# A change to a kernel

A Trainium2 kernel in raw Bass. Each change is traced through the code before it is run; then its result is given, and at the end why.

## The inputs

From the reference program:

~~~python
kernel_name = 'mk_adaln_ffn_d2_seqx_r8_1f5007'
~~~

The reference program's inputs, by name, type and shape:

~~~text
x: float32 [64, 32, 512]
cond_128: float32 [64, 128]
fside_S_0: float32 [32]
L0_cond_weight: float32 [32, 8, 9]
L0_cond_c_weight: float32 [32, 128]
L0_ffn_weight: float32 [512, 512]
L1_cond_W0: float32 [128, 128]
L1_cond_b0: float32 [128]
L1_cond_W1: float32 [128, 128]
L1_cond_b1: float32 [128]
L1_cond_W2: float32 [128, 8]
L1_cond_b2: float32 [8]
L1_cond_weight: float32 [8, 32, 32, 1]
L1_cond_bias_k: float32 [8, 32]
L1_ffn_kernel: bool [512, 512]
L1_ffn_scale: float32 []
~~~

## The kernel

This version passes the check below.

~~~python
from contextlib import ExitStack
import concourse.bass as bass
from concourse import mybir
P = 128
F32 = mybir.dt.float32
F32R = mybir.dt.float32r
F16 = mybir.dt.float16
U8 = mybir.dt.uint8
ALU = mybir.AluOpType
ACT = mybir.ActivationFunctionType
AX_X = mybir.AxisListType.X
QMAX = 127.0
HALF_BIAS = 1536.0
ROUND = 1.5 * 2.0 ** 23 + 0x6600
TINY = 1.2e-38
def adaln_ffn(nc, x, cond, fside, conv_w, cond_w, ffn0_w, w0, b0, w1, b1, w2, b2, mix_w, mix_b,
              ffn1_w, ffn1_scale, out):
    B, C, L = x.shape
    D = cond.shape[1]
    _, CG, TAPS = conv_w.shape
    G = C // CG
    NK = w2.shape[1]
    NB = P // C
    NT = B // NB
    LC = L // P
    PAD = TAPS // 2
    SH = 2
    MS = (TAPS + 1) // SH
    CH = C // 2
    GH = G // 2
    NR = P // (CH * SH)
    HL = L // SH
    XW = L + 2 * PAD
    OL = P // C
    OH = C // OL
    NQ = B * C // 512
    NX = 2
    NX1 = 6
    NH = 3
    WARM = (11, 2, 2)
    assert D == P and CH * SH == C and NR == 4 and MS * SH == TAPS + 1 and NT == 16 and NQ == 4
    x_rows = x.rearrange("b c l -> (b c) l")
    out_rows = out.rearrange("b c l -> (b c) l")
    with ExitStack() as ctx:
        def sb(name, shape, dt=F32):
            return ctx.enter_context(nc.sbuf_tensor(name, shape, dt))
        def sem(name):
            return ctx.enter_context(nc.semaphore(name))
        ident = sb("ident", [P, P])
        ident_h = sb("ident_h", [P, P], F16)
        ones = sb("ones", [P, P])
        ones_r = sb("ones_r", [2, P], F32R)
        ones_h = sb("ones_h", [P, 512], F16)
        half_col = sb("half_col", [P, 1])
        table_col = sb("table_col", [P, 2])
        group_mask = sb("group_mask", [C, G])
        row_mask = sb("row_mask", [P, 2 * NR])
        low_high = sb("low_high", [P, 2])
        ident_p = sb("ident_p", [P, P], F16)
        conv_raw = sb("conv_raw", [C, CG, TAPS])
        conv_spread = sb("conv_spread", [C, MS, SH, G, CG, SH])
        conv_st = sb("conv_st", [P, MS, CH, SH])
        fside_row = sb("fside_row", [1, C])
        fside_rep = sb("fside_rep", [1, 2, NB, CH, SH])
        bias_col = sb("bias_col", [P, 2, NT])
        cond_raw = sb("cond_raw", [B, D])
        cond_w_raw = sb("cond_w_raw", [C, D])
        cond_T = sb("cond_T", [D, B])
        cond_wT = sb("cond_wT", [D, 2, NB, CH, SH])
        q_raw = sb("q_raw", [P, LC, L])
        q_round = sb("q_round", [P, LC, L])
        q_max = sb("q_max", [P, 3, LC])
        q_inv = sb("q_inv", [P, LC])
        wq = sb("wq", [P, LC, L], F16)
        w_scale = sb("w_scale", [P, L])
        sign_raw = sb("sign_raw", [P, LC, L], U8)
        sign = sb("sign", [P, LC, L], F32R)
        scale_col = sb("scale_col", [P, 1])
        w0_sb = sb("w0_sb", [D, P])
        w1_sb = sb("w1_sb", [P, P])
        w2_sb = sb("w2_sb", [P, NK])
        b0_col = sb("b0_col", [P, 1])
        b1_col = sb("b1_col", [P, 1])
        b2_rows = sb("b2_rows", [B, NK])
        mixk = sb("mixk", [NK, C, C])
        mixb = sb("mixb", [NK, C])
        hid = sb("hid", [P, 2, B])
        att = sb("att", [B, 3, NK])
        att_s = sb("att_s", [B, 4])
        att_T = sb("att_T", [NK, B])
        aggb = sb("aggb", [B, 2, C], F32R)
        aggb_row = sb("aggb_row", [2, B * C], F32R)
        aggb_bc = sb("aggb_bc", [P, NT, P])
        mix = sb("mix", [P, NT, P])
        agg_sb = sb("agg_sb", [2 * C, OH * B])
        xs = sb("xs", [P, NX, 2, NB, XW])
        ysb = sb("ysb", [P, 4, 2, HL])
        row_max = sb("row_max", [P, 2, 2, 2])
        row_swap = sb("row_swap", [P, 2, 2, 2])
        row_both = sb("row_both", [P, 2, 2, 2])
        c_scale = sb("c_scale", [P, 2, 2, 2])
        c_inv = sb("c_inv", [P, 2, 2, 2])
        n_scale = sb("n_scale", [P, 2, 2, 2])
        n_high = sb("n_high", [P, 2, 2])
        a_scale = sb("a_scale", [P, NT])
        rounded = sb("rounded", [P, 4, 2, HL])
        xq = sb("xq", [P, 2, 4 * P], F16)
        xr = sb("xr", [P, 4, L])
        delta = sb("delta", [P, 2, L], F16)
        x1 = sb("x1", [P, NX1, L])
        z = sb("z", [P, 2, L])
        z_hi = sb("z_hi", [P, NH, L], F32R)
        z_lo = sb("z_lo", [P, NH, L], F32R)
        res = sb("res", [P, 4, L])
        ps = ctx.enter_context(nc.psum_tensor("ps", [P, 8, 512], F32))
        Y = [ps[:, r, :] for r in range(NR)]
        TURN, ACC, Z, FIN = ps[:, 4, :], ps[:, 5, :], ps[:, 6, :], ps[:, 7, :]
        SMALL = Z
        QTURN = [TURN, ACC, TURN, ACC]
        SPREAD = [Z, FIN, FIN, FIN]
        LAST = [TURN, ACC]
        WSC = Z
        warm_set = sem("warm_set"); pads_set = sem("pads_set"); consts_set = sem("consts_set")
        ident_part = sem("ident_part"); ident_ready = sem("ident_ready"); ident_h_ready = sem("ident_h_ready")
        mask_part = sem("mask_part"); mask_ready = sem("mask_ready"); gelu_table = sem("gelu_table")
        rowm_part = sem("rowm_part"); rowm_ready = sem("rowm_ready"); low_high_ready = sem("low_high_ready")
        mix_zeroed = sem("mix_zeroed"); sign_ready = sem("sign_ready"); spread_zeroed = sem("spread_zeroed")
        cond_in = sem("cond_in"); cond_w_in = sem("cond_w_in"); conv_in = sem("conv_in"); fside_in = sem("fside_in")
        q_in = [sem(f"q_in{a}") for a in range(LC)]
        sign_in = sem("sign_in"); scale_in = sem("scale_in")
        w0_in = sem("w0_in"); b0_in = sem("b0_in"); w1_in = sem("w1_in"); b1_in = sem("b1_in")
        w2_in = sem("w2_in"); b2_in = sem("b2_in"); mixk_in = sem("mixk_in"); mixb_in = sem("mixb_in")
        cond_turned = sem("cond_turned"); cond_copied = sem("cond_copied")
        spread_ready = sem("spread_ready"); conv_turned = sem("conv_turned"); conv_copied = sem("conv_copied")
        ctx_ready = sem("ctx_ready"); fside_copied = sem("fside_copied"); bias_copied = sem("bias_copied")
        h_mm = sem("h_mm"); h_ready = sem("h_ready")
        logits_mm = sem("logits_mm"); soft_step = sem("soft_step"); exp_ready = sem("exp_ready"); exp_table = sem("exp_table")
        att_ready = sem("att_ready"); att_turned = sem("att_turned"); att_copied = sem("att_copied")
        aggb_mm = sem("aggb_mm"); aggb_hi = sem("aggb_hi"); aggb_lo = sem("aggb_lo"); aggb_rows = sem("aggb_rows")
        agg_mm = sem("agg_mm"); agg_copied = sem("agg_copied"); agg_in = sem("agg_in"); agg_own = sem("agg_own"); agg_spread = sem("agg_spread"); bc_mm = sem("bc_mm"); bc_copied = sem("bc_copied")
        q_maxima = sem("q_maxima"); q_scales = sem("q_scales"); q_floored = sem("q_floored")
        q_inverted = sem("q_inverted"); q_rounded = sem("q_rounded"); q_turned = sem("q_turned")
        wq_ready = sem("wq_ready"); wsc_mm = sem("wsc_mm"); wsc_ready = sem("wsc_ready")
        x_in = [[[sem(f"x_in{s}{q}{h}") for h in range(2)] for q in range(2)] for s in range(NX)]
        xr_in = [sem(f"xr_in{s}") for s in range(4)]
        stored = [sem(f"stored{s}") for s in range(4)]
        conv_done = sem("conv_done"); y_ready = sem("y_ready"); max_done = sem("max_done")
        swap_done = sem("swap_done"); both_done = sem("both_done"); cscale_done = sem("cscale_done")
        cinv_done = sem("cinv_done"); nscale_done = sem("nscale_done"); nhigh_done = sem("nhigh_done")
        ascale_done = sem("ascale_done"); quant_done = sem("quant_done"); turn_done = sem("turn_done")
        xq_ready = sem("xq_ready"); ffn0_done = sem("ffn0_done"); delta_ready = sem("delta_ready")
        x1_ready = sem("x1_ready"); mix_done = sem("mix_done"); z_ready = sem("z_ready")
        hi_ready = sem("hi_ready"); lo_ready = sem("lo_ready"); ffn1_done = sem("ffn1_done")
        res_ready = sem("res_ready")
        def need(eng, s, value):
            if value > 0:
                eng.wait_ge(s, value)
        def slot(t):
            return t // 4 % NX
        def mix_block(b, ol):
            return mix[C * b:C * (b + 1), :, C * b + ol:C * (b + 1):OL]
        def agg_block(b, ol, src=FIN):
            return src[C * ol:C * (ol + 1), :].rearrange("p (o t b) -> p b t o", o=OH, b=NB)[:, b]
        def load_shift(eng, t, s):
            q, h = t // 2 % 2, t % 2
            eng.dma_start(xs[64 * h + s:64 * (h + 1):SH, slot(t), q, :, PAD - s:PAD - s + L],
                          x[NB * t:NB * (t + 1)].rearrange("b c l -> c b l")).then_inc(x_in[slot(t)][q][h], 16)
        block = ctx.enter_context(nc.Block())
        @block.sync
        def _(sp):
            def load_x(t, s):
                need(sp, conv_done, t // 2 - 2 * NX + 1)
                load_shift(sp, t, s)
            def load_rows(t):
                need(sp, x1_ready, t - 3)
                sp.dma_start(xr[:, t % 4, :], x_rows[P * t:P * (t + 1), :]).then_inc(xr_in[t % 4], 16)
            def store_half(t, h):
                half = slice(HL * h, HL * (h + 1))
                sp.wait_ge(res_ready, t + 1 + h)
                sp.dma_start(out_rows[P * t:P * (t + 1), half], res[:, t % 4, half]).then_inc(stored[t % 4], 16)
            def store(t):
                sp.wait_ge(res_ready, t + 1)
                sp.dma_start(out_rows[P * t:P * (t + 1), :], res[:, t % 4, :]).then_inc(stored[t % 4], 16)
            def load_q(a):
                sp.dma_start(q_raw[:, a, :], ffn0_w[P * a:P * (a + 1), :]).then_inc(q_in[a], 16)
            sp.dma_start(conv_raw[:], conv_w).then_inc(conv_in, 16)
            sp.dma_start(w0_sb[:], w0).then_inc(w0_in, 16)
            sp.wait_ge(pads_set, 2)
            load_x(0, 0)
            load_x(0, 1)
            load_x(1, 0)
            load_x(1, 1)
            sp.wait_ge(x_in[0][0][0], 32)
            load_q(0)
            load_q(1)
            sp.wait_ge(x_in[0][0][1], 32)
            load_q(2)
            load_q(3)
            load_x(2, 0)
            sp.wait_ge(q_in[1], 16)
            load_x(2, 1)
            load_x(3, 0)
            sp.wait_ge(q_in[3], 16)
            load_x(3, 1)
            load_x(4, 0)
            sp.wait_ge(x_in[0][1][0], 32)
            load_x(4, 1)
            load_x(5, 0)
            sp.wait_ge(x_in[0][1][1], 32)
            load_x(5, 1)
            load_rows(0)
            load_rows(1)
            sp.wait_ge(x_in[1][0][0], 32)
            sp.dma_start(sign_raw[:], ffn1_w.rearrange("(a p) f -> p a f", p=P)).then_inc(sign_in, 16)
            sp.dma_start(scale_col[:], ffn1_scale.partition_broadcast(P)).then_inc(scale_in, 16)
            load_rows(2)
            sp.wait_ge(x_in[1][0][1], 32)
            load_rows(3)
            load_x(6, 0)
            load_x(6, 1)
            sp.wait_ge(xr_in[2], 16)
            load_x(7, 0)
            load_x(7, 1)
            sp.wait_ge(x_in[1][1][0], 32)
            load_x(8, 0)
            load_x(8, 1)
            sp.wait_ge(x_in[1][1][1], 32)
            load_x(9, 0)
            load_x(9, 1)
            for t in range(4, NT + 5):
                if t < NT:
                    load_rows(t)
                if t + 6 < NT:
                    load_x(t + 6, 0)
                    load_x(t + 6, 1)
                if 0 <= t - 5 < NT - 1:
                    store(t - 5)
            store_half(NT - 1, 0)
            store_half(NT - 1, 1)
            for s in range(4):
                sp.wait_ge(stored[s], 16 * (NT // 4) + (16 if s == 3 else 0))
        @block.tensor
        def _(pe):
            def warm(n, out):
                for _ in range(n):
                    pe.matmul(out, ones_h[:, 0:P], ones_h[:, 0:out.shape[-1]], start=True, stop=True)
            def hidden1():
                pe.wait_ge(w0_in, 16)
                pe.matmul(SMALL[:, 0:B], w0_sb[:], cond_T[:, 0:B], start=True, stop=True).then_inc(h_mm, 1)
            def hidden2():
                pe.wait_ge(h_ready, 1)
                pe.wait_ge(w1_in, 16)
                pe.matmul(SMALL[:, B:2 * B], w1_sb[:], hid[:, 0, :], start=True, stop=True).then_inc(h_mm, 1)
            def logits():
                pe.wait_ge(h_ready, 2)
                pe.wait_ge(w2_in, 16)
                pe.matmul(SMALL[0:B, 2 * B:2 * B + NK], hid[:, 1, :], w2_sb[:], start=True, stop=True)\
                  .then_inc(logits_mm, 1)
            def ffn0_weights(a):
                pe.wait_ge(q_rounded, a + 1)
                need(pe, wq_ready, a - 1)
                for ih in range(2):
                    for p in range(2):
                        first = 4 * P * ih + 2 * p
                        mm = pe.transpose(QTURN[a].bitcast(F16)[:, P * (2 * ih + p):P * (2 * ih + p + 1)],
                                          q_round[:, a, :].bitcast(F16)[:, first:first + 4 * P - 3:4], ident_h[:])
                mm.then_inc(q_turned, 1)
            def ffn0_scales():
                pe.wait_ge(q_scales, 2)
                pe.wait_ge(aggb_lo, 1)
                for a in range(LC):
                    mm = pe.matmul(WSC[:, P * a:P * (a + 1)],
                                   q_max[:, 1, a:a + 1].to_broadcast([P, P]), ident[:],
                                   start=True, stop=True)
                mm.then_inc(wsc_mm, 1)
            def attention():
                pe.wait_ge(att_ready, 1)
                pe.transpose(SMALL[0:NK, 3 * B:4 * B], att[:, 2, :], ident[0:B, 0:B]).then_inc(att_turned, 1)
            def mixing_bias():
                pe.wait_ge(att_copied, 1)
                pe.wait_ge(mixb_in, 16)
                pe.matmul(SMALL[0:B, 4 * B:4 * B + C], att_T[:], mixb[:], start=True, stop=True).then_inc(aggb_mm, 1)
            def mixing_weights(hs):
                pe.wait_ge(mixk_in, 16)
                for h in hs:
                    mm = pe.matmul(FIN[:, B * h:B * (h + 1)],
                                   mixk[:, OL * h:OL * (h + 1), :].rearrange("k o c -> k (o c)"), att_T[:],
                                   start=True, stop=True)
                if h == OH - 1:
                    mm.then_inc(agg_mm, 1)
            def spread_bias(n):
                pe.wait_ge(aggb_rows, 32)
                pe.wait_ge(consts_set, 3)
                need(pe, bc_copied, n)
                pe.matmul(SPREAD[n], ones_r[:], aggb_row[:, 512 * n:512 * (n + 1)], start=True, stop=True).then_inc(bc_mm, 1)
            def conv_inputs(n, qs):
                for q in qs:
                    for h in range(2):
                        pe.wait_ge(x_in[n % NX][q][h], 32 * (n // NX + 1))
                need(pe, y_ready, 2 * (4 * n + 2 * qs[0]))
            def conv_step(n, qs, m):
                for r in range(NR):
                    for j in range(NB):
                        mm = pe.matmul(Y[r][C * j:C * (j + 1), HL * qs[0]:HL * (qs[-1] + 1)],
                                       conv_st[C * r:C * (r + 1), m].rearrange("k o p -> k (o p)"),
                                       xs[C * r:C * (r + 1), n % NX, qs[0]:qs[-1] + 1, j, SH * m:SH * m + L - 1:SH],
                                       start=(m == 0), stop=(m == MS - 1), tile_position=(C * r, C * j))
                return mm
            def turn_tile(t):
                pe.wait_ge(quant_done, t + 1)
                need(pe, xq_ready, t)
                for g in range(2):
                    for ih in range(2):
                        first = 2 * P * ih
                        turned = TURN[:, 2 * P * ih:2 * P * (ih + 1)].rearrange("i (p j g o) -> i g p j o", p=SH, j=NB, g=2)
                        mm = pe.matmul(turned[:, g], rounded[:, t % 4, g, :].bitcast(F16)[:, first:first + 2 * P:2],
                                       ident_p[:], start=True, stop=True)
                mm.then_inc(turn_done, 1)
            def ffn0_tile(t):
                pe.wait_ge(xq_ready, t + 1)
                need(pe, delta_ready, t)
                for c in range(LC):
                    mm = pe.matmul(ACC, xq[:, t % 2, P * c:P * (c + 1)], wq[:, c, :], start=(c == 0), stop=(c == LC - 1))
                mm.then_inc(ffn0_done, 1)
            def mix_tile(t):
                pe.wait_ge(x1_ready, t + 1)
                need(pe, z_ready, t)
                for c in range(LC):
                    mm = pe.matmul(Z[:, P * c:P * (c + 1)], x1[:, t % NX1, P * c:P * (c + 1)], mix[:, t, :],
                                   start=True, stop=True)
                mm.then_inc(mix_done, 1)
            def ffn1_tile(t):
                pe.wait_ge(hi_ready, t + 1)
                need(pe, res_ready, t)
                for c in range(LC):
                    pe.matmul(FIN, z_hi[:, t % NH, P * c:P * (c + 1)], sign[:, c, :], start=(c == 0), stop=False)
                pe.wait_ge(lo_ready, t + 1)
                for c in range(LC):
                    mm = pe.matmul(FIN, z_lo[:, t % NH, P * c:P * (c + 1)], sign[:, c, :], start=False,
                                   stop=(c == LC - 1))
                mm.then_inc(ffn1_done, 1)
            def ffn1_last(t):
                pe.wait_ge(hi_ready, t + 1)
                pe.wait_ge(xq_ready, t + 1)
                pe.wait_ge(delta_ready, t + 1)
                for h in range(2):
                    for c in range(LC):
                        pe.matmul(LAST[h][:, 0:HL], z_hi[:, t % NH, P * c:P * (c + 1)],
                                  sign[:, c, HL * h:HL * (h + 1)], start=(c == 0), stop=False)
                pe.wait_ge(lo_ready, t + 1)
                for h in range(2):
                    for c in range(LC):
                        mm = pe.matmul(LAST[h][:, 0:HL], z_lo[:, t % NH, P * c:P * (c + 1)],
                                       sign[:, c, HL * h:HL * (h + 1)], start=False, stop=(c == LC - 1))
                    mm.then_inc(ffn1_done, 1)
            pe.wait_ge(warm_set, 1)
            warm(WARM[0], Y[0])
            pe.wait_ge(ident_ready, 1)
            pe.wait_ge(cond_in, 16)
            pe.transpose(TURN[:, 0:B], cond_raw[:], ident[0:B, 0:B]).then_inc(cond_turned, 1)
            pe.wait_ge(spread_ready, SH * SH)
            for m in range(MS):
                mm = pe.transpose(ACC[:, C * m:C * (m + 1)], conv_spread[:, m].rearrange("o p g c s -> o (p g c s)"),
                                  ident[0:C, 0:C])
            mm.then_inc(conv_turned, 1)
            pe.wait_ge(cond_copied, 1)
            hidden1()
            pe.wait_ge(cond_w_in, 16)
            pe.transpose(TURN[:, B:B + C], cond_w_raw[:], ident[0:C, 0:C]).then_inc(cond_turned, 1)
            warm(WARM[1], Y[0])
            hidden2()
            warm(WARM[2], Y[0])
            pe.wait_ge(conv_copied, 2 * SH)
            conv_inputs(0, [0])
            conv_step(0, [0], 0)
            logits()
            conv_step(0, [0], 1)
            pe.wait_ge(cond_copied, 3)
            pe.wait_ge(fside_copied, 2)
            for g in range(2):
                pe.matmul(FIN[:, B * g:B * (g + 1)], cond_wT[:, g].rearrange("d j o p -> d (j o p)"), cond_T[:],
                          start=True, stop=False)
                mm = pe.matmul(FIN[:, B * g:B * (g + 1)], fside_rep[:, g].rearrange("a j o p -> a (j o p)"),
                               ones[0:1, 0:B], start=False, stop=True)
            mm.then_inc(ctx_ready, 1)
            conv_step(0, [0], 2)
            conv_step(0, [0], 3)
            attention()
            conv_step(0, [0], 4).then_inc(conv_done, 1)
            mixing_bias()
            pe.wait_ge(bias_copied, NB)
            mixing_weights(range(0, 4))
            pe.wait_ge(ident_h_ready, 2)
            ffn0_weights(0)
            ffn0_weights(1)
            mixing_weights(range(4, OH))
            ffn0_weights(2)
            ffn0_weights(3)
            conv_inputs(0, [1])
            conv_step(0, [1], 0)
            conv_step(0, [1], 1)
            ffn0_scales()
            pe.wait_ge(wq_ready, LC)
            turn_tile(0)
            conv_step(0, [1], 2)
            ffn0_tile(0)
            turn_tile(1)
            conv_step(0, [1], 3)
            conv_step(0, [1], 4).then_inc(conv_done, 1)
            ffn0_tile(1)
            pe.wait_ge(wsc_ready, 1)
            spread_bias(0)
            pe.wait_ge(agg_copied, 1)
            pe.wait_ge(agg_own, 1)
            pe.wait_ge(agg_spread, 2 * NB)
            for t in range(4, NT + 5):
                if t % 2 == 0 and t < NT:
                    conv_inputs(t // 4, [t // 2 % 2])
                    for m in range(MS if t != 6 else 2):
                        mm = conv_step(t // 4, [t // 2 % 2], m)
                    if t != 6:
                        mm.then_inc(conv_done, 1)
                if t == 4:
                    spread_bias(1)
                    mix_tile(0)
                if 2 <= t - 2 < NT:
                    turn_tile(t - 2)
                if t == 4:
                    spread_bias(2)
                if t == 5:
                    pe.wait_ge(bc_copied, 4)
                    pe.wait_ge(sign_ready, 2)
                if 0 <= t - 5 < NT - 1:
                    ffn1_tile(t - 5)
                if t - 5 == NT - 1:
                    ffn1_last(t - 5)
                if t == 6:
                    for m in range(2, MS):
                        mm = conv_step(t // 4, [t // 2 % 2], m)
                    mm.then_inc(conv_done, 1)
                if 2 <= t - 2 < NT:
                    ffn0_tile(t - 2)
                if 1 <= t - 3 < NT:
                    mix_tile(t - 3)
                if t == 4:
                    spread_bias(3)
        @block.vector
        def _(dve):
            dve.memset(xs[:].rearrange("p n q b w -> p (n q b) w")[:, :, 0:PAD], 0.0).then_inc(pads_set, 1)
            dve.memset(xs[:].rearrange("p n q b w -> p (n q b) w")[:, :, PAD + L - 1:XW], 0.0).then_inc(pads_set, 1)
            dve.memset(ones_h[:], 1.0).then_inc(warm_set, 1)
            dve.memset(conv_spread[:].rearrange("o m p g c s -> o (m p g c s)"), 0.0).then_inc(spread_zeroed, 1)
            dve.memset(ones[:], 1.0).then_inc(consts_set, 1)
            dve.memset(ones_r[:].bitcast(F32), 1.0).then_inc(consts_set, 1)
            dve.memset(half_col[:], -HALF_BIAS).then_inc(consts_set, 1)
            def conv_weights():
                dve.wait_ge(mask_ready, 1)
                dve.wait_ge(conv_in, 16)
                dve.wait_ge(spread_zeroed, 1)
                for p in range(SH):
                    for s in range(SH):
                        ms = [m for m in range(MS) if 0 <= SH * m + s - p < TAPS]
                        first = SH * ms[0] + s - p
                        taps = conv_raw[:, :, first:first + SH * len(ms) - 1:SH].rearrange("o c m -> o m c")
                        own = group_mask[:].unsqueeze(1).unsqueeze(3).to_broadcast([C, len(ms), G, CG])
                        dve.tensor_tensor(conv_spread[:, ms[0]:ms[-1] + 1, p, :, :, s],
                                          taps.unsqueeze(2).to_broadcast([C, len(ms), G, CG]), own, ALU.mult)\
                           .then_inc(spread_ready, 1)
            def conv_copy():
                dve.wait_ge(conv_turned, 1)
                for p in range(SH):
                    halves = ACC[64 * p:64 * (p + 1), 0:MS * C].rearrange("k (m h o) -> k m o h", m=MS, h=2)
                    for h in range(2):
                        dve.tensor_reduce(conv_st[64 * h:64 * (h + 1), :, :, p], halves, AX_X, ALU.add)\
                           .then_inc(conv_copied, 1)
            def conv_bias():
                dve.wait_ge(ctx_ready, 1)
                for j in range(NB):
                    dve.tensor_copy(bias_col[C * j:C * (j + 1)],
                                    FIN[C * j:C * (j + 1), 0:2 * B].rearrange("r (g t j) -> r j g t", g=2, j=NB)[:, j])\
                       .then_inc(bias_copied, 1)
            def ffn0_maximum(a):
                dve.wait_ge(q_in[a], 16)
                dve.tensor_reduce(q_max[:, 0, a:a + 1], q_raw[:, a, :], AX_X, ALU.max, apply_absolute_value=True)\
                   .then_inc(q_maxima, 1)
            def ffn0_inverses(h):
                a = slice(2 * h, 2 * h + 2)
                dve.wait_ge(q_maxima, 2 * h + 2)
                dve.tensor_scalar(q_max[:, 2, a], q_max[:, 0, a], 1.0 / QMAX, TINY, ALU.mult, ALU.max).then_inc(q_floored, 1)
                dve.tensor_scalar(q_max[:, 1, a], q_max[:, 0, a], 1.0 / QMAX, None, ALU.mult).then_inc(q_scales, 1)
                dve.wait_ge(q_floored, h + 1)
                dve.reciprocal(q_inv[:, a], q_max[:, 2, a]).then_inc(q_inverted, 1)
            def ffn0_scales():
                dve.wait_ge(wsc_mm, 1)
                dve.tensor_copy(w_scale[:], WSC).then_inc(wsc_ready, 1)
            def softmax_first():
                dve.wait_ge(logits_mm, 1)
                dve.wait_ge(b2_in, 16)
                dve.tensor_tensor(att[:, 0, :], SMALL[0:B, 2 * B:2 * B + NK], b2_rows[:], ALU.add).then_inc(soft_step, 1)
                dve.wait_ge(soft_step, 1)
                dve.tensor_reduce(att_s[:, 0:1], att[:, 0, :], AX_X, ALU.max).then_inc(soft_step, 1)
                dve.wait_ge(soft_step, 2)
                dve.tensor_scalar(att_s[:, 1:2], att_s[:, 0:1], -1.0, None, ALU.mult).then_inc(soft_step, 1)
            def softmax_second():
                dve.wait_ge(exp_ready, 1)
                dve.reciprocal(att_s[:, 3:4], att_s[:, 2:3]).then_inc(soft_step, 1)
                dve.wait_ge(soft_step, 4)
                dve.tensor_scalar(att[:, 2, :], att[:, 1, :], att_s[:, 3:4], None, ALU.mult).then_inc(att_ready, 1)
            def attention_copy():
                dve.wait_ge(att_turned, 1)
                dve.tensor_copy(att_T[:], SMALL[0:NK, 3 * B:4 * B]).then_inc(att_copied, 1)
            def mixed_bias():
                dve.wait_ge(aggb_mm, 1)
                dve.tensor_copy(aggb[:, 0, :], SMALL[0:B, 4 * B:4 * B + C]).then_inc(aggb_hi, 1)
                dve.wait_ge(aggb_hi, 1)
                dve.tensor_tensor(aggb[:, 1, :], SMALL[0:B, 4 * B:4 * B + C], aggb[:, 0, :].bitcast(F32), ALU.subtract)\
                   .then_inc(aggb_lo, 1)
            def mixing_weights(ol):
                dve.wait_ge(mix_zeroed, 1)
                dve.wait_ge(agg_mm, 1)
                for b in range(NB):
                    last = dve.tensor_copy(mix_block(b, ol), agg_block(b, ol))
                last.then_inc(agg_copied, 1)
            def maxima(t):
                q, h = t // 2 % 2, t % 2
                dve.wait_ge(y_ready, 2 * t + 2)
                need(dve, quant_done, t - 3)
                dve.tensor_reduce(row_max[:, q, h, :], ysb[:, t % 4], AX_X, ALU.max, apply_absolute_value=True)\
                   .then_inc(max_done, 1)
            def scales(t, n):
                q, hs = t // 2 % 2, slice(t % 2, t % 2 + n)
                flat = lambda a: a[:, q, hs, :].rearrange("r h g -> r (h g)")
                done = t + n
                dve.wait_ge(max_done, done)
                dve.stream_shuffle(flat(row_swap), flat(row_max), [i ^ 1 for i in range(32)]).then_inc(swap_done, n)
                dve.wait_ge(swap_done, done)
                dve.scalar_tensor_tensor(out=flat(row_both), in0=flat(row_max), scalar=QMAX * TINY, in1=flat(row_swap),
                                         op0=ALU.max, op1=ALU.max).then_inc(both_done, n)
                dve.wait_ge(both_done, done)
                dve.tensor_scalar(flat(c_scale), flat(row_both), 1.0 / QMAX, None, ALU.mult).then_inc(cscale_done, n)
                dve.wait_ge(cscale_done, done)
                dve.reciprocal(flat(c_inv), flat(c_scale)).then_inc(cinv_done, n)
                dve.stream_shuffle(flat(n_scale), flat(c_scale), [2 * (i % 16) for i in range(32)]).then_inc(nscale_done, n)
                dve.wait_ge(nscale_done, done)
                dve.tensor_scalar(n_high[:, q, hs], n_scale[:, q, hs, 1], low_high[:, 1:2], None, ALU.mult)\
                   .then_inc(nhigh_done, n)
                dve.wait_ge(nhigh_done, done)
                dve.scalar_tensor_tensor(out=a_scale[:, t:t + n], in0=n_scale[:, q, hs, 0], scalar=low_high[:, 0:1],
                                         in1=n_high[:, q, hs], op0=ALU.mult, op1=ALU.add).then_inc(ascale_done, n)
            def dequantise(t):
                dve.wait_ge(ffn0_done, t + 1)
                dve.wait_ge(ascale_done, t + 1)
                need(dve, x1_ready, t - 1)
                dve.scalar_tensor_tensor(out=delta[:, t % 2, :], in0=ACC, scalar=a_scale[:, t:t + 1],
                                         in1=w_scale[:], op0=ALU.mult, op1=ALU.mult).then_inc(delta_ready, 1)
            def mix_bias(t):
                dve.wait_ge(mix_done, t + 1)
                dve.wait_ge(bc_copied, t // 4 + 1)
                need(dve, hi_ready, t - 1)
                need(dve, lo_ready, t - 1)
                dve.tensor_tensor(z[:, t % 2, :].rearrange("p (c r) -> p c r", c=LC),
                                  Z.rearrange("p (c r) -> p c r", c=LC),
                                  aggb_bc[:, t:t + 1, :].to_broadcast([P, LC, P]), ALU.add).then_inc(z_ready, 1)
            def result(t):
                dve.wait_ge(ffn1_done, t + 1)
                need(dve, stored[t % 4], 16 * (t // 4))
                dve.scalar_tensor_tensor(out=res[:, t % 4, :], in0=FIN, scalar=scale_col[:, 0:1],
                                         in1=x1[:, t % NX1, :], op0=ALU.mult, op1=ALU.add).then_inc(res_ready, 1)
            def result_half(t, h):
                half = slice(HL * h, HL * (h + 1))
                dve.wait_ge(ffn1_done, t + 1 + h)
                need(dve, stored[t % 4], 16 * (t // 4))
                dve.scalar_tensor_tensor(out=res[:, t % 4, half], in0=LAST[h][:, 0:HL], scalar=scale_col[:, 0:1],
                                         in1=x1[:, t % NX1, half], op0=ALU.mult, op1=ALU.add).then_inc(res_ready, 1)
            conv_weights()
            dve.wait_ge(cond_turned, 1)
            dve.tensor_copy(cond_T[:], TURN[:, 0:B]).then_inc(cond_copied, 1)
            conv_copy()
            dve.wait_ge(cond_turned, 2)
            for g in range(2):
                dve.tensor_copy(cond_wT[:, g], TURN[:, B + CH * g:B + CH * (g + 1)].unsqueeze(1).unsqueeze(3)
                                .to_broadcast([D, NB, CH, SH])).then_inc(cond_copied, 1)
            dve.wait_ge(fside_in, 16)
            for g in range(2):
                dve.tensor_copy(fside_rep[:, g], fside_row[:, CH * g:CH * (g + 1)].unsqueeze(1).unsqueeze(3)
                                .to_broadcast([1, NB, CH, SH])).then_inc(fside_copied, 1)
            dve.wait_ge(rowm_ready, 1)
            dve.tensor_reduce(low_high[:], row_mask[:].rearrange("r (k h) -> r h k", h=2), AX_X, ALU.add)\
               .then_inc(low_high_ready, 1)
            dve.wait_ge(low_high_ready, 1)
            softmax_first()
            softmax_second()
            ffn0_maximum(0)
            conv_bias()
            attention_copy()
            ffn0_maximum(1)
            ffn0_inverses(0)
            ffn0_maximum(2)
            ffn0_maximum(3)
            ffn0_inverses(1)
            mixed_bias()
            maxima(0)
            maxima(1)
            scales(0, 2)
            ffn0_scales()
            dve.wait_ge(wsc_ready, 1)
            dequantise(0)
            mixing_weights(2)
            dequantise(1)
            maxima(2)
            maxima(3)
            scales(2, 2)
            dve.wait_ge(scale_in, 16)
            for t in range(4, NT + 5):
                if 0 <= t - 4 < NT:
                    mix_bias(t - 4)
                if t % 2 == 0 and t < NT:
                    maxima(t)
                if t % 2 == 1 and t < NT - 1:
                    scales(t - 1, 2)
                if 0 <= t - 5 < NT - 1:
                    result(t - 5)
                if t % 2 == 0 and t < NT:
                    maxima(t + 1)
                if 2 <= t - 2 < NT:
                    dequantise(t - 2)
                if t == NT - 2:
                    scales(t, 2)
            result_half(NT - 1, 0)
            result_half(NT - 1, 1)
        @block.scalar
        def _(act):
            act.dma_start(cond_raw[:], cond).then_inc(cond_in, 16)
            act.dma_start(cond_w_raw[:], cond_w).then_inc(cond_w_in, 16)
            act.dma_start(w1_sb[:], w1).then_inc(w1_in, 16)
            act.dma_start(fside_row[:], fside.rearrange("(a c) -> a c", a=1)).then_inc(fside_in, 16)
            act.dma_start(w2_sb[:], w2).then_inc(w2_in, 16)
            act.dma_start(b2_rows[:], b2.partition_broadcast(B)).then_inc(b2_in, 16)
            act.wait_ge(consts_set, 3)
            act.activation(table_col[:, 0:1], half_col[:], ACT.Gelu).then_inc(gelu_table, 1)
            def hidden(n, bias_in, bias):
                act.wait_ge(h_mm, n + 1)
                act.wait_ge(bias_in, 16)
                act.activation(hid[:, n, :], SMALL[:, B * n:B * (n + 1)], ACT.Gelu, bias=bias).then_inc(h_ready, 1)
            def ffn0_weights(a):
                act.wait_ge(q_turned, a + 1)
                act.activation(wq[:, :, P * a:P * (a + 1)],
                               QTURN[a].bitcast(F16)[:, 0:L].rearrange("p (c f) -> p c f", c=LC),
                               ACT.Identity, bias=half_col[:, 0:1]).then_inc(wq_ready, 1)
            def exponentials():
                act.wait_ge(soft_step, 3)
                act.activation(att[:, 1, :], att[:, 0, :], ACT.Exp, bias=att_s[:, 1:2],
                               accum_out=att_s[:, 2:3]).then_inc(exp_ready, 1)
            def mixing_weights():
                act.wait_ge(agg_mm, 1)
                act.activation(agg_sb[:], FIN[0:2 * C], ACT.Copy).then_inc(agg_in, 1)
            def mixing_weights_own(ol):
                act.wait_ge(mix_zeroed, 1)
                act.wait_ge(agg_mm, 1)
                for b in range(NB):
                    last = act.activation(mix_block(b, ol), agg_block(b, ol), ACT.Copy)
                last.then_inc(agg_own, 1)
            def spread_bias(n):
                act.wait_ge(bc_mm, n + 1)
                act.activation(aggb_bc[:, 4 * n:4 * (n + 1), :].rearrange("p t r -> p (t r)"), SPREAD[n], ACT.Copy)\
                   .then_inc(bc_copied, 1)
            def convolved(t, g):
                act.wait_ge(conv_done, t // 2 + 1)
                act.wait_ge(bias_copied, NB)
                need(act, quant_done, t - 3)
                act.activation(ysb[:, t % 4, g, :], Y[2 * (t % 2) + g][:, HL * (t // 2 % 2):HL * (t // 2 % 2 + 1)],
                               ACT.Identity, bias=bias_col[:, g, t:t + 1]).then_inc(y_ready, 1)
            def quantised(t):
                act.wait_ge(turn_done, t + 1)
                need(act, ffn0_done, t - 1)
                act.activation(xq[:, t % 2, :], TURN, ACT.Identity, bias=half_col[:, 0:1])\
                   .then_inc(xq_ready, 1)
            def high_part(t):
                act.wait_ge(z_ready, t + 1)
                need(act, ffn1_done, t - NH + 1)
                act.activation(z_hi[:, t % NH, :], z[:, t % 2, :], ACT.Copy).then_inc(hi_ready, 1)
            hidden(0, b0_in, b0_col[:, 0:1])
            hidden(1, b1_in, b1_col[:, 0:1])
            act.activation(table_col[:, 1:2], half_col[:], ACT.Exp).then_inc(exp_table, 1)
            exponentials()
            convolved(0, 0)
            convolved(0, 1)
            convolved(1, 0)
            convolved(1, 1)
            ffn0_weights(0)
            ffn0_weights(1)
            mixing_weights()
            ffn0_weights(2)
            ffn0_weights(3)
            quantised(0)
            quantised(1)
            convolved(2, 0)
            convolved(2, 1)
            convolved(3, 0)
            convolved(3, 1)
            mixing_weights_own(3)
            spread_bias(0)
            convolved(4, 0)
            spread_bias(1)
            convolved(4, 1)
            quantised(2)
            spread_bias(2)
            high_part(0)
            convolved(5, 0)
            convolved(5, 1)
            spread_bias(3)
            for t in range(5, NT + 5):
                if t % 2 == 0:
                    if 0 <= t - 4 < NT:
                        high_part(t - 4)
                    if t < NT:
                        convolved(t, 0)
                if 2 <= t - 2 < NT:
                    quantised(t - 2)
                if t % 2 != 0 and 0 <= t - 4 < NT:
                    high_part(t - 4)
                if t % 2 == 0 and t < NT:
                    convolved(t, 1)
                    convolved(t + 1, 0)
                    convolved(t + 1, 1)
        @block.gpsimd
        def _(pool):
            nc.gpsimd.memset(ident[:], 0.0).then_inc(ident_part, 1)
            pool.wait_ge(ident_part, 1)
            nc.gpsimd.affine_select(out=ident[:], in_=ident[:], compare_op=ALU.not_equal, fill=1.0, base=0,
                                    pattern=[[-1, P]], channel_multiplier=1).then_inc(ident_ready, 1)
            nc.gpsimd.memset(group_mask[:], 1.0).then_inc(mask_part, 1)
            pool.wait_ge(mask_part, 1)
            nc.gpsimd.affine_select(out=group_mask[:], in_=group_mask[:], compare_op=ALU.is_ge, fill=0.0, base=0,
                                    pattern=[[-CG, G]], channel_multiplier=1).then_inc(mask_part, 1)
            pool.wait_ge(mask_part, 2)
            nc.gpsimd.affine_select(out=group_mask[:], in_=group_mask[:], compare_op=ALU.is_ge, fill=0.0,
                                    base=CG - 1, pattern=[[CG, G]], channel_multiplier=-1).then_inc(mask_ready, 1)
            pool.dma_start(b0_col[:], b0.rearrange("(c a) -> c a", a=1)).then_inc(b0_in, 16)
            pool.dma_start(b1_col[:], b1.rearrange("(c a) -> c a", a=1)).then_inc(b1_in, 16)
            pool.dma_start(mixk[:], mix_w).then_inc(mixk_in, 16)
            pool.dma_start(mixb[:], mix_b).then_inc(mixb_in, 16)
            pool.wait_ge(ident_ready, 1)
            nc.gpsimd.tensor_copy(ident_h[:], ident[:]).then_inc(ident_h_ready, 1)
            nc.gpsimd.tensor_copy(ident_p[:].rearrange("k (p o) -> k p o", p=SH), ident[:].rearrange("k (o p) -> k p o", p=SH))\
              .then_inc(ident_h_ready, 1)
            nc.gpsimd.memset(row_mask[:], 1.0).then_inc(rowm_part, 1)
            pool.wait_ge(rowm_part, 1)
            nc.gpsimd.affine_select(out=row_mask[:], in_=row_mask[:], compare_op=ALU.is_ge, fill=0.0, base=0,
                                    pattern=[[-CH, 2 * NR]], channel_multiplier=1).then_inc(rowm_part, 1)
            pool.wait_ge(rowm_part, 2)
            nc.gpsimd.affine_select(out=row_mask[:], in_=row_mask[:], compare_op=ALU.is_ge, fill=0.0,
                                    base=CH - 1, pattern=[[CH, 2 * NR]], channel_multiplier=-1).then_inc(rowm_ready, 1)
            nc.gpsimd.memset(mix[:], 0.0).then_inc(mix_zeroed, 1)
            for a in range(LC):
                pool.wait_ge(q_inverted, a // 2 + 1)
                nc.gpsimd.tensor_scalar(q_round[:, a, :], q_raw[:, a, :], q_inv[:, a:a + 1], ROUND, ALU.mult, ALU.add)\
                  .then_inc(q_rounded, 1)
            def quantise(t):
                q, h = t // 2 % 2, t % 2
                pool.wait_ge(cinv_done, t + 1)
                pool.wait_ge(y_ready, 2 * t + 2)
                need(pool, turn_done, t - 3)
                for g in range(2):
                    last = nc.gpsimd.tensor_scalar(rounded[:, t % 4, g, :], ysb[:, t % 4, g, :], c_inv[:, q, h, g:g + 1], ROUND,
                                                   ALU.mult, ALU.add)
                last.then_inc(quant_done, 1)
            def signs(h):
                rows = slice(2 * h, 2 * h + 2)
                pool.wait_ge(sign_in, 16)
                nc.gpsimd.tensor_scalar(sign[:, rows], sign_raw[:, rows], 2.0, -1.0, ALU.mult, ALU.add).then_inc(sign_ready, 1)
            def first_sum(t):
                pool.wait_ge(delta_ready, t + 1)
                pool.wait_ge(xr_in[t % 4], 16 * (t // 4 + 1))
                need(pool, res_ready, t - NX1 + 1)
                nc.gpsimd.tensor_tensor(x1[:, t % NX1, :], xr[:, t % 4, :], delta[:, t % 2, :], ALU.add)\
                  .then_inc(x1_ready, 1)
            def low_part(t):
                pool.wait_ge(hi_ready, t + 1)
                need(pool, ffn1_done, t - NH + 1)
                nc.gpsimd.tensor_tensor(z_lo[:, t % NH, :], z[:, t % 2, :], z_hi[:, t % NH, :].bitcast(F32), ALU.subtract)\
                  .then_inc(lo_ready, 1)
            pool.wait_ge(aggb_lo, 1)
            for h in range(2):
                pool.dma_start(aggb_row[h:h + 1, :].bitcast(F32).rearrange("a (b o) -> a b o", b=B),
                               aggb[:, h, :].bitcast(F32)).then_inc(aggb_rows, 16)
            quantise(0)
            quantise(1)
            pool.wait_ge(mix_zeroed, 1)
            pool.wait_ge(agg_in, 1)
            pool.wait_ge(quant_done, 2)
            for ol in range(2):
                for b in range(NB):
                    need(pool, agg_spread, NB * ol + b)
                    nc.gpsimd.tensor_copy(mix_block(b, ol), agg_block(b, ol, agg_sb)).then_inc(agg_spread, 1)
            pool.wait_ge(agg_spread, 2 * NB)
            first_sum(0)
            signs(0)
            first_sum(1)
            signs(1)
            quantise(2)
            quantise(3)
            for t in range(4, NT + 5):
                if 0 <= t - 4 < NT:
                    low_part(t - 4)
                if t % 2 == 1 and t < NT - 1:
                    quantise(t - 1)
                    quantise(t)
                if 2 <= t - 2 < NT:
                    first_sum(t - 2)
                if t in (NT - 2, NT - 1):
                    quantise(t)
_INS = ['x', 'cond_128', 'fside_S_0', 'L0_cond_weight', 'L0_cond_c_weight', 'L0_ffn_weight', 'L1_cond_W0',
        'L1_cond_b0', 'L1_cond_W1', 'L1_cond_b1', 'L1_cond_W2', 'L1_cond_b2', 'L1_cond_weight',
        'L1_cond_bias_k', 'L1_ffn_kernel', 'L1_ffn_scale']
def kernel(**inputs):
    import numpy as _np
    import concourse.bacc as _bacc
    from concourse import mybir as _mybir
    from concourse.bass_utils import run_bass_kernel_spmd as _run
    nc = _bacc.Bacc("TRN2", target_bir_lowering=False, num_devices=1)
    arrays, args = {}, []
    for name in _INS:
        a = _np.ascontiguousarray(inputs[name])
        if name == 'L1_ffn_scale':
            a = a.reshape(1)
        if name == 'L1_cond_weight':
            a = a.reshape(a.shape[:3])
        arrays[f"in_{name}_dram"] = a
        args.append(nc.dram_tensor(f"in_{name}_dram", a.shape, _mybir.dt.from_np(a.dtype), kind="ExternalInput").ap())
    out = nc.dram_tensor("out_0_dram", arrays["in_x_dram"].shape, _mybir.dt.float32, kind="ExternalOutput").ap()
    adaln_ffn(nc, *args, out)
    r = _run(nc, [arrays], core_ids=[0])
    return r.results[0]["out_0_dram"]
~~~

## The check

Each version is built for the chip and then run in the instruction-level simulator with its race detector on. The run must end, and the outputs must be finite and agree with the reference within bounds. A version can fail by a data race, a semaphore race, a deadlock, NaN or inf, wrong values, a read of memory that it has not written, or a refusal by the build. The simulator fills memory that was never written with NaN and refuses most reads of bytes that still belong to an earlier tile. The race detector takes semaphore waits and drains, with what follows from them, as order. Queue order serves between TensorE's matmuls and transposes, except in the row-tile case below; on another engine it does not order a compute instruction's write after an earlier compute instruction's read, whatever the distance. It also counts as data races, when nothing orders them, two engines on one PSUM bank and 32-partition quadrant, reads included; two matmuls from different row tiles of one tiling mode into one bank and quadrant; and two Pool instructions in which different Q7 cores both read or both write the same 16 partitions, the cores being counted from each operand's start partition. A wait on an engine's compute instruction covers its earlier compute instructions. Most reads of SBUF or PSUM bytes last written under another tensor's name are refused, padding included.

## Change 1, to the kernel above

~~~diff
--- before.py
+++ after.py
@@ -37,7 +37,7 @@
     NX = 2
     NX1 = 6
     NH = 3
-    WARM = (11, 2, 2)
+    WARM = (11, 2, 2, 2, 2)
     assert D == P and CH * SH == C and NR == 4 and MS * SH == TAPS + 1 and NT == 16 and NQ == 4
     x_rows = x.rearrange("b c l -> (b c) l")
     out_rows = out.rearrange("b c l -> (b c) l")
@@ -187,13 +187,13 @@
             sp.dma_start(w0_sb[:], w0).then_inc(w0_in, 16)
             sp.wait_ge(pads_set, 2)
             load_x(0, 0)
+            load_x(1, 0)
             load_x(0, 1)
-            load_x(1, 0)
             load_x(1, 1)
             sp.wait_ge(x_in[0][0][0], 32)
             load_q(0)
+            sp.wait_ge(x_in[0][0][1], 32)
             load_q(1)
-            sp.wait_ge(x_in[0][0][1], 32)
             load_q(2)
             load_q(3)
             load_x(2, 0)
@@ -358,6 +358,8 @@
             pe.wait_ge(ident_ready, 1)
             pe.wait_ge(cond_in, 16)
             pe.transpose(TURN[:, 0:B], cond_raw[:], ident[0:B, 0:B]).then_inc(cond_turned, 1)
+            pe.wait_ge(cond_w_in, 16)
+            pe.transpose(TURN[:, B:B + C], cond_w_raw[:], ident[0:C, 0:C]).then_inc(cond_turned, 1)
             pe.wait_ge(spread_ready, SH * SH)
             for m in range(MS):
                 mm = pe.transpose(ACC[:, C * m:C * (m + 1)], conv_spread[:, m].rearrange("o p g c s -> o (p g c s)"),
@@ -365,16 +367,8 @@
             mm.then_inc(conv_turned, 1)
             pe.wait_ge(cond_copied, 1)
             hidden1()
-            pe.wait_ge(cond_w_in, 16)
-            pe.transpose(TURN[:, B:B + C], cond_w_raw[:], ident[0:C, 0:C]).then_inc(cond_turned, 1)
             warm(WARM[1], Y[0])
             hidden2()
-            warm(WARM[2], Y[0])
-            pe.wait_ge(conv_copied, 2 * SH)
-            conv_inputs(0, [0])
-            conv_step(0, [0], 0)
-            logits()
-            conv_step(0, [0], 1)
             pe.wait_ge(cond_copied, 3)
             pe.wait_ge(fside_copied, 2)
             for g in range(2):
@@ -383,17 +377,23 @@
                 mm = pe.matmul(FIN[:, B * g:B * (g + 1)], fside_rep[:, g].rearrange("a j o p -> a (j o p)"),
                                ones[0:1, 0:B], start=False, stop=True)
             mm.then_inc(ctx_ready, 1)
-            conv_step(0, [0], 2)
-            conv_step(0, [0], 3)
+            logits()
+            warm(WARM[2], Y[0])
+            pe.wait_ge(conv_copied, 2 * SH)
+            conv_inputs(0, [0])
+            for m in range(MS - 1):
+                conv_step(0, [0], m)
             attention()
             conv_step(0, [0], 4).then_inc(conv_done, 1)
             mixing_bias()
             pe.wait_ge(bias_copied, NB)
+            warm(WARM[3], TURN)
             mixing_weights(range(0, 4))
+            warm(WARM[4], ACC)
+            mixing_weights(range(4, OH))
             pe.wait_ge(ident_h_ready, 2)
             ffn0_weights(0)
             ffn0_weights(1)
-            mixing_weights(range(4, OH))
             ffn0_weights(2)
             ffn0_weights(3)
             conv_inputs(0, [1])
@@ -410,9 +410,6 @@
             ffn0_tile(1)
             pe.wait_ge(wsc_ready, 1)
             spread_bias(0)
-            pe.wait_ge(agg_copied, 1)
-            pe.wait_ge(agg_own, 1)
-            pe.wait_ge(agg_spread, 2 * NB)
             for t in range(4, NT + 5):
                 if t % 2 == 0 and t < NT:
                     conv_inputs(t // 4, [t // 2 % 2])
@@ -421,6 +418,9 @@
                     if t != 6:
                         mm.then_inc(conv_done, 1)
                 if t == 4:
+                    pe.wait_ge(agg_copied, 1)
+                    pe.wait_ge(agg_own, 1)
+                    pe.wait_ge(agg_spread, 2 * NB)
                     spread_bias(1)
                     mix_tile(0)
                 if 2 <= t - 2 < NT:
@@ -575,7 +575,6 @@
             conv_weights()
             dve.wait_ge(cond_turned, 1)
             dve.tensor_copy(cond_T[:], TURN[:, 0:B]).then_inc(cond_copied, 1)
-            conv_copy()
             dve.wait_ge(cond_turned, 2)
             for g in range(2):
                 dve.tensor_copy(cond_wT[:, g], TURN[:, B + CH * g:B + CH * (g + 1)].unsqueeze(1).unsqueeze(3)
@@ -584,17 +583,18 @@
             for g in range(2):
                 dve.tensor_copy(fside_rep[:, g], fside_row[:, CH * g:CH * (g + 1)].unsqueeze(1).unsqueeze(3)
                                 .to_broadcast([1, NB, CH, SH])).then_inc(fside_copied, 1)
+            conv_copy()
             dve.wait_ge(rowm_ready, 1)
             dve.tensor_reduce(low_high[:], row_mask[:].rearrange("r (k h) -> r h k", h=2), AX_X, ALU.add)\
                .then_inc(low_high_ready, 1)
             dve.wait_ge(low_high_ready, 1)
             softmax_first()
+            conv_bias()
             softmax_second()
             ffn0_maximum(0)
-            conv_bias()
-            attention_copy()
             ffn0_maximum(1)
             ffn0_inverses(0)
+            attention_copy()
             ffn0_maximum(2)
             ffn0_maximum(3)
             ffn0_inverses(1)
@@ -614,9 +614,15 @@
             for t in range(4, NT + 5):
                 if 0 <= t - 4 < NT:
                     mix_bias(t - 4)
+                if t == 6:
+                    result(t - 5)
+                    maxima(t)
+                    dequantise(t - 2)
+                    maxima(t + 1)
+                    continue
                 if t % 2 == 0 and t < NT:
                     maxima(t)
-                if t % 2 == 1 and t < NT - 1:
+                if t % 2 == 1 and t < NT:
                     scales(t - 1, 2)
                 if 0 <= t - 5 < NT - 1:
                     result(t - 5)
@@ -624,8 +630,6 @@
                     maxima(t + 1)
                 if 2 <= t - 2 < NT:
                     dequantise(t - 2)
-                if t == NT - 2:
-                    scales(t, 2)
             result_half(NT - 1, 0)
             result_half(NT - 1, 1)
         @block.scalar
@@ -687,9 +691,9 @@
             convolved(0, 1)
             convolved(1, 0)
             convolved(1, 1)
+            mixing_weights()
             ffn0_weights(0)
             ffn0_weights(1)
-            mixing_weights()
             ffn0_weights(2)
             ffn0_weights(3)
             quantised(0)
@@ -713,10 +717,12 @@
                 if t % 2 == 0:
                     if 0 <= t - 4 < NT:
                         high_part(t - 4)
-                    if t < NT:
+                    if t < NT and t != 6:
                         convolved(t, 0)
                 if 2 <= t - 2 < NT:
                     quantised(t - 2)
+                if t == 6:
+                    convolved(t, 0)
                 if t % 2 != 0 and 0 <= t - 4 < NT:
                     high_part(t - 4)
                 if t % 2 == 0 and t < NT:
~~~

### Trace

1. Hunks in order.
- H1: `WARM` gets two more entries.
- H2 (SP): the first `load_x` calls are reordered; the wait `x_in[0][0][1] >= 32` moves above `load_q(1)`.
- H3, H4 (PE): the `cond_w_raw` transpose into `TURN[:, B:B + C]` (bank 4) moves up, directly behind the `cond_raw` transpose into `TURN[:, 0:B]`. Both increment `cond_turned`. The early conv steps, `logits()` and the `conv_copied` wait move down.
- H5 (PE): `logits()` follows the ctx matmuls; conv steps 0..3 run in one loop; new `warm(WARM[3], TURN)` and `warm(WARM[4], ACC)`; all `mixing_weights` come before `ffn0_weights`.
- H6, H7 (PE): the waits on `agg_copied`, `agg_own`, `agg_spread` move into trip t == 4, after its conv.
- H8, H9 (DVE): `conv_copy()` moves after the fside copies; `conv_bias()` and `attention_copy()` move.
- H10, H11 (DVE): special order at t == 6; `scales(14, 2)` moves from t = 14 to t = 15.
- H12, H13 (ACT): `mixing_weights()` moves before `ffn0_weights(0)`; at t == 6 `convolved(6, 0)` follows `quantised(4)`.

2. Shapes. `NR = P // (CH * SH) = 4` with `CH * SH == C` gives C = 32, NB = 4, and NT = 16 gives B = 64. NQ = 64·32/512 = 4 agrees with the assert. OL = 4, OH = 8. `conv_step(0, [0], 4)` ends the group, so MS = 5. The four `q_in` loads give LC = 4, L = 512.

3. H2. `x_in[0][0][h]` is incremented by tile h only, shifts 0 and 1, 16 each. All four loads are issued before the first wait for 32, so each count still means both shifts landed. `load_q(1)` only leaves later. Closed by `sp.wait_ge(x_in[0][0][1], 32)` having both its DMAs above it.

4. H3, the writes to bank 4. PE now runs:
- T1: `pe.transpose(TURN[:, 0:B], cond_raw[:], ...).then_inc(cond_turned, 1)`, partitions 0..127, columns 0..63.
- `pe.wait_ge(cond_w_in, 16)`.
- T2: `pe.transpose(TURN[:, B:B + C], cond_w_raw[:], ...).then_inc(cond_turned, 1)`, partitions 0..127, columns 64..95.
The waits in front of T2 are `warm_set`, `ident_ready`, `cond_in`, `cond_w_in`. In the old order `pe.wait_ge(cond_copied, 1)` stood above T2; it now stands below it.

5. The read of bank 4. DVE runs `dve.wait_ge(cond_turned, 1)` and then `dve.tensor_copy(cond_T[:], TURN[:, 0:B]).then_inc(cond_copied, 1)`, partitions 0..127, columns 0..63. Question: does anything order this copy against T2?
- T2 after the copy: PE would need `cond_copied >= 1` before T2. `cond_w_in` comes from an ACT-queue DMA that waits on nothing from DVE. `warm_set` comes from a DVE memset ahead of the copy. No such order exists.
- T2 before the copy: the copy waits for value 1, which T1's increment gives; the Trainium skill, "PSUM — Partial Sum Buffer", states that matmuls complete in program order, so 1 means T1 only. The wait for 2 stands after the copy. The earlier DVE waits in `conv_weights()` are `mask_ready`, `conv_in`, `spread_zeroed`, from Pool, SP and DVE, none of which follow T2.
The columns are disjoint, but the same page warns that two engines on one bank and quadrant collide even at different addresses, and the check counts that as a data race. Here a PE write and a DVE read meet in bank 4 on all four quadrants with no order in either direction. This holds on every schedule.

6. Is the wait on `cond_turned` itself ambiguous? Both increments come from PE instructions in order, so value 1 is always met by T1 and value 2 by T2. The semaphore is sound; the fault in step 5 is on the memory.

7. H4, H5, H8, early cycle test. DVE: `cond_T` copy, wait `cond_turned` 2, two `cond_wT` copies (`cond_copied` = 3), fside copies, `conv_copy()` waiting `conv_turned` 1. PE gives `conv_turned` after `spread_ready` 4, before it waits `cond_copied` 1, 3 and `conv_copied` 4. Nothing waits in a circle. Then `softmax_first` needs `logits_mm`, `conv_bias` needs `ctx_ready`; PE issues both before the conv steps. `attention()` needs `att_ready` from `softmax_second`, which needs only ACT's `exponentials`. DVE's `ffn0_maximum(0)`, `(1)` wait on SP loads, which wait on `x_in` only.

8. Bank 6 (SMALL). `logits()` waits `h_ready` 2, which covers both ACT reads in `hidden`. `attention()` writes after `att_ready`, which follows the read in `softmax_first`. `mixing_bias()` writes after `att_copied`. Each write has its wait.

9. New warm matmuls. `warm(WARM[3], TURN)` writes all 512 columns of bank 4; its last reader was the `cond_wT` copy, covered by `pe.wait_ge(cond_copied, 3)`. `warm(WARM[4], ACC)` writes bank 5; the reader `conv_copy` is covered by `pe.wait_ge(conv_copied, 2 * SH)`. Operands are fp16 `ones_h`, N = 512, one bank, as in the first warm. `ffn0_weights` overwrites both banks later in PE order. FIN writes in `mixing_weights` follow `bias_copied >= 4`.

10. H12. ACT `mixing_weights()` waits `agg_mm`, now given before `ffn0_weights(0)` on PE, so the new ACT order matches. ACT reads FIN partitions 0..63. DVE `mixing_weights(2)` reads partitions 64..95 and ACT own(3) 96..127, different quadrants. DVE's earlier FIN read in `conv_bias` is ordered through `bias_copied` and `agg_mm`.

11. H6, H7. The moved waits guard `spread_bias(1)` (writes FIN) and `mix_tile(0)` (reads `mix`), and still stand above both. Only conv pair 4, 5 passes them; it touches Y banks and `xs`. `agg_spread >= 8` carries `agg_in`, which covers ACT's read of FIN. This closes.

12. H10, H13, t = 6. PE: conv m 0, 1; `turn_tile(4)`; `ffn1_tile(1)`; conv m 2..4 (`conv_done` 4); `ffn0_tile(4)`. ACT: `high_part(2)`, `quantised(4)`, then `convolved(6, ·)` needing `conv_done` 4. DVE: `mix_bias(2)`, `result(1)` needing `ffn1_done` 2, `maxima(6)` needing `y_ready` 14, `dequantise(4)` needing `ffn0_done` 5, `maxima(7)`. `ffn0_tile(4)` needs `xq_ready` 5 and `delta_ready` 4, both earlier. `res_ready`, `max_done`, `delta_ready` keep their order.

13. H11, the tail. Pool `quantise(14)` at its t = 14 waits `cinv_done` 15, now given at DVE t = 15. Before it DVE runs `mix_bias(11)`: `mix_done` 12 comes from PE t = 14, needing `x1_ready` 12 from Pool t = 13; `lo_ready` 10 comes from Pool t = 13; `hi_ready` 10 from ACT t = 13. `turn_tile(14)` is at PE t = 16. Before `scales(14, 2)` at t = 15, DVE does not wait on Pool t = 14 `quantise` or later, so there is no cycle. `max_done` 16 was given at DVE t = 14.

14. Weighing. One fault was found: T2's write into `TURN[:, B:B + C]` and the DVE copy out of `TURN[:, 0:B]` share bank 4 with no order, since `pe.wait_ge(cond_copied, 1)` now comes after T2. It lies in the first few instructions and is unordered on every schedule. The later reorderings close without a cycle. The forecast is a data race, a PSUM bank conflict on bank 4.

Verdict before the run: it fails with a data race (chance of passing: 4 in 100).

### Result

The version failed with a data race.

~~~text
PsumBankConflict: PSUM bank conflict (core 0): DVE READ(ps) and the earlier PE WRITE(ps) both use PSUM bank 4, partitions 0-31, and nothing orders them: the earlier instruction is PE instruction #13 and engine DVE is only synchronized with PE instructions through #12.
Prior Instruction I-204 :  PE Matmult wait:S[cond_w_in]>=16 out=[dt.float32@ps_set+2112:[[4096, 128], [1, 32]]] in=[dt.float32@ident_set:[[128, 32], [1, 32]], dt.float32@cond_w_raw_set:[[128, 32], [1, 128]]] start_tensor_calc=True stop_tensor_calc=True is_transpose=True tile_size=(32, 128) tile_position=(0, 0)  update:S[cond_turned]++1
Current Instruction I-1451 : DVE TensorCopy wait:S[cond_turned]>=1 out=[dt.float32@cond_T_set:[[64, 128], [1, 64]]] in=[dt.float32@ps_set+2048:[[4096, 128], [1, 64]]]  update:S[cond_copied]++1
~~~

## Trying a fix

Step 5 found this fault: I-204, PE instruction #13, is T2 into `TURN[:, B:B + C]`, and I-1451 is the `cond_T` copy, whose `cond_turned` wait for 1 covers PE only through #12. Waiting for 2 covers T2 and keeps its early place.

~~~diff
--- before.py
+++ after.py
@@ -574,5 +574,5 @@
                                          in1=x1[:, t % NX1, half], op0=ALU.mult, op1=ALU.add).then_inc(res_ready, 1)
             conv_weights()
-            dve.wait_ge(cond_turned, 1)
+            dve.wait_ge(cond_turned, 2)
             dve.tensor_copy(cond_T[:], TURN[:, 0:B]).then_inc(cond_copied, 1)
             dve.wait_ge(cond_turned, 2)
~~~

Count 2 puts T2 before the `cond_T` copy, and the next PE write to bank 4, `warm(WARM[3], TURN)`, follows `cond_copied` 3. T2 waits only for `cond_w_in` and earlier setup, so no circle arises; the old wait for 2 becomes redundant. The remaining risk is a fault hidden by this early stop, in the moved FIN and SMALL accesses or the orders at t = 6 and t = 15. Their waits close when recounted, so passing is likely. Chance of passing: 92 in 100.

The patched version passed the check.

The run confirms that a wait for `cond_turned` 2 removes the bank 4 conflict and that no second fault was hidden behind it; the patched version was not run on a chip. The patch cures the fault and keeps every line that the change moved on PE. It makes the `cond_T` copy wait for T2 and so for `cond_w_in`. A `pe.wait_ge(cond_copied, 1)` above T2 would be another place to mend, untested.

## Why change 1 failed

The deciding rule comes from the check: two engines on one PSUM bank and quadrant need an order, even on disjoint columns. Before the change, `pe.wait_ge(cond_copied, 1)` stood above the second transpose and held it behind the copy.

A chip would be harmed whenever the two overlap in time: the Trainium skill, "PSUM — Partial Sum Buffer", states that such a pair raises `PSUM_COLLISION` and that colliding readers mostly get wrong data. A chip run of this version: not run.

The trace in hindsight. Step 5 decided it. Two statements are false; neither touches the outcome. Step 3, "incremented by tile h only": `slot(8)` is 8 // 4 % 2 = 0 with q = 0, so tile 8 + h also increments `x_in[0][0][h]`, later, from 32 to 64. Step 7, "wait on `x_in` only": those loads also stand behind `sp.wait_ge(pads_set, 2)`. The trace named no second fault. The patched version keeps the load order of step 3 and the reorderings of steps 7 to 13, so the simulator found no cycle or race in them. No step rested on left-out lines.

To carry over. When a TensorE write into PSUM is moved earlier, list the waits it jumps over and check each read or write by another engine in the same bank and quadrant, disjoint columns included. A wait for the first of two increments on a semaphore does not by itself order the reader after the instruction that gives the second; where the two, on different engines, use the same PSUM bank and quadrant, some other wait must order them, in one direction or the other.
